# A change to a kernel

A Trainium2 kernel in raw Bass. Each change is traced through the code before it is run; then its result is given, and at the end why.

## The inputs

The reference program's inputs, by name, type and shape:

~~~text
x: float32 [4, 128, 128]
ctx_1024: float32 [4, 2048, 128]
mask_BxSxS2_bk1: bool [4, 128, 2048]
L0_xattn_Wq: float32 [128, 128]
L0_xattn_bq: float32 [128]
L0_xattn_Wk: float32 [128, 128]
L0_xattn_bk: float32 [128]
L0_xattn_Wv: float32 [128, 128]
L0_xattn_bv: float32 [128]
L0_xattn_Wo: float32 [128, 128]
L0_xattn_bo: float32 [128]
L0_attn_rms_w: float32 [128]
L0_attn_in_proj_w: float32 [128, 800]
L0_attn_in_proj_b: float32 [800]
L0_attn_conv_w: float32 [256, 4]
L0_attn_conv_b: float32 [256]
L0_attn_gate_w: float32 [256, 112]
L0_attn_gate_b: float32 [112]
L0_attn_log_dt_scale: float32 [16]
L0_attn_Q_w: float32 [256, 256]
L0_attn_readout_w: float32 [32, 256]
L0_attn_out_w: float32 [256, 128]
L0_attn_gn_w: float32 [256]
L0_attn_gn_b: float32 [256]
L0_attn_D_param: float32 [256]
L0_ffn_kernel: float32 [128, 128]
L0_ffn_bias: float32 [128]
L0_ffn_a: float32 [128, 16]
L0_ffn_b: float32 [16, 128]
~~~

## The kernel

This version passes the check below. Parts that the changes do not touch are left out, as marked.

~~~python
from contextlib import ExitStack
import concourse.bass as bass
from concourse import mybir
ALU = mybir.AluOpType
ACT = mybir.ActivationFunctionType
F32 = mybir.dt.float32
BF16 = mybir.dt.bfloat16
U8 = mybir.dt.uint8
U16 = mybir.dt.uint16
I32 = mybir.dt.int32
AX = mybir.AxisListType
P = 128
NB = 4
S = 128
DM = 128
NK = 2048
H = 16
DH = DM // H
BLK = 512
KT = BLK // P
TOK = NB * S
DI = 256
HD = DI // H
C = 4
NC = S // C
NPAIR = C * (C - 1) // 2
BIG = 1.0e30
SCALE = float(DH) ** -0.5
EPS_LN = 1e-5
EPS_RMS = 1e-6
GN = 16
LN2 = 0.6931471805599453
ONES_PAIR = 1.0 + 0x3F80 / 2.0 ** 23
NBLK = NK // BLK
UNITS = 2 * KT
ALL_MASKED = NB * (NK - BLK) // 2 * 0x0101
K_LEVEL = [0, 1, 2, 0, 1, 0]
Q_LEVEL = [0, 0, 0, 1, 1, 2]
NTERM = len(K_LEVEL)
MROW = NTERM * DH
VEC = {n: i for i, n in enumerate(
    ["bq", "bk", "rms", "xg_b0", "xg_b1", "k_b0", "k_b1", "z_b0", "z_b1", "v_b"]
    + [f"cw{i}{j}" for i in range(2) for j in range(4)]
    + ["cb0", "cb1", "gn_w0", "gn_w1", "gn_b0", "gn_b1", "d0", "d1", "gate_b", "log_dt", "freq", "sgn",
       "eps_ln", "eps_both", "root_shift", "norm_floor", "norm_eps", "one"])}
NVEC = len(VEC)
def perceiver_kernel(nc, x, ctx_t, mask, wq, wk, wv, wo, vec, rows, ident, avg, heads, w_in, w_gate, w_q, w_read,
                     w_out, ffn_w, ffn_at, ffn_b, out):
    ctx = ExitStack()
    with ctx:
        def sb(name, shape, dt=F32):
            return ctx.enter_context(nc.sbuf_tensor(name, shape, dt))
        def pb(name, shape, dt=F32):
            return ctx.enter_context(nc.psum_tensor(name, shape, dt))
        def sem(name):
            return ctx.enter_context(nc.semaphore(name))
        scratch = nc.dram_tensor("scratch", [2 * DI + 2 * H + 9 * H, TOK], F32, kind="Internal").ap()
        ROW_K, ROW_Q, ROW_V, ROW_G = 0, DI, 2 * DI, 2 * DI + 2 * H
        ROW_N = ROW_G + 7 * H
# ... lines 60 to 70 left out
        heads_sb = sb("heads_sb", [P, 2, H])
# ... lines 72 to 83 left out
        mv = sb("mv", [P, NB, 2])
        lnv = sb("lnv", [P, NB])
        rstd = sb("rstd", [P, NB])
        xn = sb("xn", [P, NB, DM])
        xn_t = sb("xn_t", [P, TOK])
        xb = sb("xb", [P, NB, DM])
        q_f = sb("q_f", [P, TOK])
# ... lines 91 to 112 left out
        def chain_view(stack, half):
            flat = stack[:, :, :].rearrange("p h k -> p (h k)").bitcast(F32)
            return flat[:, 2048 * half:2048 * (half + 1)]
# ... lines 116 to 123 left out
        SLOT = C + 1
        NS = (NC + 1) * SLOT
        bank = flat2[:, 0:(HD + 1) * NS].rearrange("p (d n) -> p d n", d=HD + 1)
        bank_c = bank.rearrange("p d (c j) -> p d c j", j=SLOT)
        at = [(HD + 1) * NS]
        def carve(n):
            at[0] += n
            return flat2[:, at[0] - n:at[0]]
# ... lines 132 to 139 left out
        squares = chain_view(k_stack[3], 0).rearrange("p (i t) -> p i t", i=4)
# ... lines 141 to 145 left out
        rq2 = sb("rq2", [P, NB])
# ... lines 147 to 163 left out
        knorm_rows = k_r[0:H, :]
        qnorm_rows = q_split[:, :, :].rearrange("p l t -> p (l t)").bitcast(F32)[0:H, 0:TOK]
        g_rows = q_r[0:7 * H, :]
        v_own, v_swap = v_flat[:, 0:S], v_flat[:, S:2 * S]
        sig_bc, sig_br = pair(v_flat, 1), pair(v_flat, 2)
# ... lines 169 to 175 left out
        T = dict(zip(names, room))
        ab, ee, uu, lnu, corr, sp = (pair(v_flat, 3 + i) for i in range(6))
# ... lines 178 to 185 left out
        gdm = sb("gdm", [P, 8])
        gdv = sb("gdv", [P, 8])
        gln = sb("gln", [P, 8])
        grs = sb("grs", [P, 8])
        gsc = sb("gsc", [P, 8])
        gbi = sb("gbi", [P, 8])
        yn = sigc
# ... lines 193 to 212 left out
        SA = [pb(f"SA{i}", [P, BLK]) for i in range(2)]
        SB = [pb(f"SB{i}", [P, 2, BLK]) for i in range(2)]
        MI = pb("MI", [P, BLK])
        OT = pb("OT", [P, BLK])
# ... lines 217 to 230 left out
        ln_var = sem("ln_var")
# ... lines 232 to 263 left out
        act_done = sem("act_done")
# ... lines 265 to 269 left out
        kp_copied = sem("kp_copied")
        vp_done = sem("vp_done")
        vp_copied = sem("vp_copied")
# ... lines 273 to 295 left out
        c1_done = sem("c1_done")
# ... lines 297 to 301 left out
        gv_done = sem("gv_done")
        grs_done = sem("grs_done")
# ... lines 304 to 319 left out
        mm_g = sem("mm_g")
# ... lines 321 to 332 left out
        g_maskset = sem("g_maskset")
        g_q = sem("g_q")
        bank_set = sem("bank_set")
        norm_copied = sem("norm_copied")
        norm_stored = sem("norm_stored")
        norm_loaded = sem("norm_loaded")
        squared = sem("squared")
        pool_done = sem("pool_done")
        phasors_done = sem("phasors_done")
        prefix_done = sem("prefix_done")
        fades_done = sem("fades_done")
        rq_done = sem("rq_done")
        rk_done = sem("rk_done")
        turn_done = sem("turn_done")
        chunks_done = sem("chunks_done")
        pool_retrieved = sem("pool_retrieved")
        norms_summed = sem("norms_summed")
# ... lines 350 to 354 left out
        dve_post = sem("dve_post")
        def col(name, n=P):
            return vec_sb[0:n, VEC[name]:VEC[name] + 1]
# ... lines 358 to 361 left out
        DVE_CHUNKS = 4
        POOL_CHUNKS = [(0, 8), (8, 8), (16, 8), (24, NC - DVE_CHUNKS - 24)]
# ... lines 364 to 381 left out
        def _(sp):
# ... lines 383 to 435 left out
            for s in range(2):
                sp.dma_start(v_own[64 * s:64 * (s + 1), :], v_src[s]).then_inc(v_loaded, 16)
                sp.dma_start(v_swap[64 * s:64 * (s + 1), :], v_src[1 - s]).then_inc(v_loaded, 16)
            sp.wait_ge(gate_copied, 1)
            sp.dma_start(scratch[ROW_G:ROW_G + 7 * H, :], g_rows).then_inc(g_stored, 16)
            sp.wait_ge(g_stored, 16)
            for s in range(2):
                sp.dma_start(g_ch[64 * s:64 * (s + 1), :, :],
                             scratch[ROW_G:ROW_G + 7 * H, :].rearrange("(h g) (b t) -> b h g t", g=7, b=NB))\
                    .then_inc(g_loaded, 16)
            for rows_of, row, copied, store, load, dst in (
                    (knorm_rows, ROW_N, norm_copied, norm_stored, norm_loaded, T["nk"]),
                    (qnorm_rows, ROW_N + H, norm_copied, norm_stored, norm_loaded, T["nq"])):
                nth = 1 if dst is T["nk"] else 2
                sp.wait_ge(copied, nth)
                sp.dma_start(scratch[row:row + H, :], rows_of).then_inc(store, 16)
                sp.wait_ge(store, 16 * nth)
                for s in range(2):
                    sp.dma_start(dst[64 * s:64 * (s + 1), :],
                                 scratch[row:row + H, :].rearrange("h (b t) -> b h t", b=NB)).then_inc(load, 16)
            sp.wait_ge(qp_copied, 2)
            sp.dma_start(scratch[ROW_Q:ROW_Q + DI, :].rearrange("(i p) t -> p i t", i=2), kq_rows[:, 2:4, :])\
                .then_inc(q_stored, 16)
            sp.wait_ge(q_stored, 16)
            for s in range(2):
                sp.dma_start(q_ch[64 * s:64 * (s + 1), :],
                             scratch[ROW_Q:ROW_Q + DI, :].rearrange("(h d) (b t) -> b h d t", d=HD, b=NB))\
                    .then_inc(q_loaded, 16)
            sp.wait_ge(res_done, 1)
            sp.dma_start(out.rearrange("b s d -> s b d"), res[:, :, :]).then_inc(stored, 16)
            sp.wait_ge(stored, 16)
        @block.gpsimd
        def _(pool):
# ... lines 469 to 490 left out
            G = nc.gpsimd
# ... lines 492 to 508 left out
            def run(ins):
                pool_n[0] += 1
                ins.then_inc(pool_done, 1)
            def settle():
                pool.wait_ge(pool_done, pool_n[0])
            def twist(re, im, dst, src, by, p0, p1):
                run(G.tensor_tensor(p0, src, by[0], ALU.mult))
                run(G.tensor_tensor(p1, src, by[1], ALU.mult))
                settle()
                run(G.tensor_tensor(re(dst), re(p0), im(p1), ALU.subtract))
                run(G.tensor_tensor(im(dst), im(p0), re(p1), ALU.add))
# ... lines 520 to 523 left out
            for r, off in enumerate((1, 2)):
                X, Y = inside[r % 2], inside[1 - r % 2]
# ... lines 526 to 535 left out
            while off < NC:
                X, Y = tot[r % 2], tot[1 - r % 2]
# ... lines 538 to 553 left out
                G.tensor_tensor(bank_c[:, 0:HD, 0:NC, 1 + j], kc[:, :, :, j],
                                fade_to_end.rearrange("p c o -> p o c").to_broadcast([P, HD, NC]), ALU.mult)\
                    .then_inc(bank_set, 1)
            pool.wait_ge(rq_done, 1)
            run(G.tensor_tensor(T["gq"][:, :], T["rq"][:, :], sig_bc[:, 1, :], ALU.mult))
            settle()
            G.tensor_tensor(T["t5"][:, :], T["gq"][:, :], ph[1][:, 0, :], ALU.mult).then_inc(turn_done, 1)
            G.tensor_tensor(T["t6"][:, :], T["gq"][:, :], ph[1][:, 1, :], ALU.mult).then_inc(turn_done, 1)
# ... lines 562 to 570 left out
        def _(act):
# ... lines 572 to 579 left out
            def k_evac(b):
                act.wait_ge(k_done, b + 1)
                src = SB[b // 2][:, b % 2, :]
                nc.scalar.activation(k_f[:, b, :], src, ACT.Identity, bias=col("bk")).then_inc(k_copied, 1)
                nc.scalar.activation(k_split[:, b, 0, :], src, ACT.Identity, bias=col("bk")).then_inc(k_copied, 1)
# ... lines 585 to 600 left out
            def v_evac(b):
                act.wait_ge(v_done, b + 1)
                nc.scalar.activation(v_ones[:, b, :, :, 0:DH],
                                     SB[b // 2][:, b % 2, :].rearrange("p (t h d) -> p t h d", t=KT, h=H), ACT.Copy)\
                    .then_inc(v_copied, 1)
# ... lines 606 to 608 left out
            def m_evac(b):
                act.wait_ge(mT_done, b + 1)
                nc.scalar.activation(m_t[:, b, :], MI[0:3 * H, 0:S // 2].bitcast(BF16), ACT.Copy).then_inc(mT_copied, 1)
            def m_stack(b):
                act.wait_ge(mT_copied, b + 1)
                act.dma_start(q_stack[MROW:MROW + 3, :, S * b:S * (b + 1)], m_t[:, b, :]).then_inc(m_stacked, 16)
# ... lines 615 to 664 left out
            def root_recip(dst, tmp, src, eps, ready, value, done, scale=1.0):
                act.wait_ge(ready, value)
                n = act_n[0] = act_n[0] + 1
                nc.scalar.activation(tmp, src, ACT.Ln, bias=eps, scale=scale).then_inc(act_done, 1)
                act.wait_ge(act_done, n)
                nc.scalar.activation(dst, tmp, ACT.Exp, scale=-0.5).then_inc(done, 1)
# ... lines 671 to 683 left out
            act.wait_ge(vp_done, 1)
            nc.scalar.activation(v_rows, SA[0][0:2 * H, :], ACT.Identity, bias=col("v_b", 2 * H)).then_inc(vp_copied, 1)
            for i in range(2):
                act.wait_ge(conv_done, i + 1)
                nc.scalar.activation(sigc[:, i, :], conv[:, i, :], ACT.Sigmoid).then_inc(sigc_done, 1)
            for i in range(2):
                act.wait_ge(z_done, i + 1)
                nc.scalar.activation(sigz[:, i, :], (SA[1], OT)[i][:, :], ACT.Sigmoid, bias=col(f"z_b{i}"))\
                    .then_inc(sigz_done, 1)
            act.wait_ge(gate_done, 1)
            nc.scalar.activation(g_rows, MI[0:7 * H, :], ACT.Identity, bias=col("gate_b", 7 * H)).then_inc(gate_copied, 1)
            for i in range(2):
                act.wait_ge(qp_done, i + 1)
                nc.scalar.activation(kq_rows[:, 2 + i, :], SB[0][:, i, :], ACT.Copy).then_inc(qp_copied, 1)
            for i, src in enumerate((SB[1][0:H, 0, :], SA[0][0:H, :])):
                act.wait_ge(norms_summed, i + 1)
                nc.scalar.activation((knorm_rows, qnorm_rows)[i], src, ACT.Copy).then_inc(norm_copied, 1)
            act.wait_ge(g_loaded, 32)
            nc.scalar.activation(sig_om[:, :], g_ch[:, 1, :], ACT.Sigmoid, scale=2.0).then_inc(sig_g, 1)
            nc.scalar.activation(sig_bc[:, :, :], g_ch[:, 2:4, :], ACT.Sigmoid).then_inc(sig_g, 1)
            nc.scalar.activation(sig_br[:, :, :], g_ch[:, 5:7, :], ACT.Sigmoid).then_inc(sig_g, 1)
            act.preload_act_table_set("natural_log_exp_and_others")
            nc.scalar.activation(ab[:, :, :], g_ch[:, 0:5:4, :], ACT.Abs).then_inc(abs_done, 1)
            act.wait_ge(abs_done, 1)
            nc.scalar.activation(ee[:, :, :], ab[:, :, :], ACT.Exp, scale=-1.0).then_inc(exp_g, 1)
            nc.scalar.activation(elds[:, :], col("log_dt"), ACT.Exp).then_inc(exp_g, 1)
            act.wait_ge(u_done, 1)
            nc.scalar.activation(lnu[:, :, :], uu[:, :, :], ACT.Ln).then_inc(ln_g, 1)
            def norm_recip(dst, tmp, src):
                nc.scalar.activation(tmp, src, ACT.Ln, scale=2.0 ** 30, bias=col("norm_floor")).then_inc(act_done, 1)
                for func, kw in ((ACT.Exp, dict(scale=0.5, bias=col("root_shift"))), (ACT.Ln, dict(bias=col("norm_eps")))):
                    act_n[0] += 1
                    act.wait_ge(act_done, act_n[0])
                    nc.scalar.activation(tmp, tmp, func, **kw).then_inc(act_done, 1)
                act_n[0] += 1
                act.wait_ge(act_done, act_n[0])
                return nc.scalar.activation(dst, tmp, ACT.Exp, scale=-1.0)
            act.wait_ge(ratio_done, 1)
            nc.scalar.activation(T["lr"][:, :], T["ratio"][:, :], ACT.Ln).then_inc(ln_g, 1)
            act.wait_ge(nsq_done, 1)
            n = act_n[0] = act_n[0] + 1
            nc.scalar.activation(T["lnsq"][:, :], T["nsq"][:, :], ACT.Ln).then_inc(act_done, 1)
            act.wait_ge(act_done, n)
            nc.scalar.activation(T["yy"][:, :], T["lnsq"][:, :], ACT.Exp, scale=-0.5).then_inc(mm_g, 1)
            act.wait_ge(ell_done, 1)
            nc.scalar.activation(T["mm"][:, :], T["ell"][:, :], ACT.Exp).then_inc(mm_g, 1)
            nc.scalar.activation(T["m2"][:, :], T["ell"][:, :], ACT.Exp, scale=2.0).then_inc(mm_g, 1)
            act.wait_ge(norm_loaded, 64)
            norm_recip(T["rk"][:, :], T["lnk"][:, :], T["nk"][:, :]).then_inc(rk_done, 1)
            act.wait_ge(c1_done, 1)
            n = act_n[0] = act_n[0] + 1
            nc.scalar.activation(T["l1"][:, :], T["c1"][:, :], ACT.Ln).then_inc(act_done, 1)
            act.wait_ge(act_done, n)
            nc.scalar.activation(T["rt"][:, :], T["l1"][:, :], ACT.Exp, scale=0.5).then_inc(mm_g, 1)
            act.wait_ge(norm_loaded, 64)
            norm_recip(T["rq"][:, :], T["lnq"][:, :], T["nq"][:, :]).then_inc(rq_done, 1)
            root_recip(grs[:, :], gln[:, :], MI[:, 8:16], col("eps_ln"), gv_done, 1, grs_done)
            for i in range(2):
                act.wait_ge(gbi_done, i + 1)
                for b in range(NB):
                    j = NB * i + b
                    nc.scalar.activation(yn[:, i, S * b:S * (b + 1)], SB[0][:, i, S * b:S * (b + 1)], ACT.Identity,
                                         scale=gsc[:, j:j + 1], bias=gbi[:, j:j + 1]).then_inc(yn_done, 1)
            root_recip(rstd[:, :], lnv[:, :], mv[:, :, 1], col("eps_ln"), ln_var, 3, ln_rstd)
            act.wait_ge(xnT_done, 3)
            nc.scalar.activation(xn_t[:, :], MI[:, :], ACT.Copy).then_inc(xnT_copied, 1)
        @block.vector
        def _(dve):
            count = [0]
            dve_done = dve_early
            def step(ins):
                count[0] += 1
                ins.then_inc(dve_done, 1)
            def link(ins):
                step(ins)
                dve.wait_ge(dve_done, count[0])
            nc.vector.memset(OT[:, :], 0.0).then_inc(ot_zeroed, 1)
            k0_filler = k_stack[0][:, :, :].rearrange("p h k -> p (h k)").bitcast(F32)
            nc.vector.memset(k0_filler[:, 0:1024], ONES_PAIR).then_inc(kst0_filled, 1)
            dve.wait_ge(s_x, 16)
            for b in range(NB):
                step(nc.vector.bn_stats(stats[:, b, :], x_sb[:, b, :]))
            dve.wait_ge(dve_done, count[0])
            for b in range(NB):
                last = nc.vector.bn_aggr(mv[:, b, :], stats[:, b, :])
                if b < NB - 1:
                    step(last)
            last.then_inc(ln_var, 1)
            dve.wait_ge(dve_done, count[0])
            nc.vector.memset(k0_filler[:, 1024:2048], ONES_PAIR).then_inc(kst0_filled, 1)
            dve.wait_ge(ln_rstd, 1)
            for b in range(NB):
                nc.vector.tensor_scalar(xn[:, b, :], x_sb[:, b, :], mv[:, b, 0:1], rstd[:, b:b + 1],
                                        ALU.subtract, ALU.mult).then_inc(xn_ready, 1)
            nc.vector.memset(k0_filler[:, 2048:4096], ONES_PAIR).then_inc(kst0_filled, 1)
            def k_levels(b):
                dve.wait_ge(k_copied, 2 * b + 2)
                link(nc.vector.tensor_tensor(k_r[:, :], k_f[:, b, :], k_split[:, b, 0, :], ALU.subtract))
                link(nc.vector.tensor_copy(k_split[:, b, 1, :], k_r[:, :]))
                nc.vector.tensor_tensor(k_split[:, b, 2, :], k_r[:, :], k_split[:, b, 1, :], ALU.subtract)\
                    .then_inc(k_split_done, 1)
                dve.wait_ge(k_split_done, b + 1)
# ... lines 786 to 795 left out
            def head_max(n):
                b, h = divmod(n, H)
                dve.wait_ge(score_done, n + 1)
                if h == 0:
                    dve.wait_ge(mask_ready, b + 1)
                if n >= 2:
                    dve.wait_ge(max_done, n - 1)
                nc.vector.tensor_tensor_reduce(junk[:, n % 2, :], SA[n % 2][:, :], mask_neg[:, b, :], 1.0, -3.0e38,
                                               ALU.add, ALU.max, mx[:, b, h:h + 1]).then_inc(max_done, 1)
            def negate_max(b):
                dve.wait_ge(max_done, H * (b + 1))
                link(nc.vector.tensor_scalar(mflag[:, :], mx[:, b, :], -0.5 * BIG, 2.0 * BIG, ALU.is_lt, ALU.mult))
                link(nc.vector.scalar_tensor_tensor(mneg[:, :], mx[:, b, :], -1.0, mflag[:, :], ALU.mult, ALU.subtract))
                link(nc.vector.tensor_copy(m_split[:, b, 0:H], mneg[:, :]))
                link(nc.vector.tensor_tensor(mrest[:, :], mneg[:, :], m_split[:, b, 0:H], ALU.subtract))
                link(nc.vector.tensor_copy(m_split[:, b, H:2 * H], mrest[:, :]))
                nc.vector.tensor_tensor(m_split[:, b, 2 * H:3 * H], mrest[:, :], m_split[:, b, H:2 * H], ALU.subtract)\
                    .then_inc(mneg_done, 1)
                dve.wait_ge(mneg_done, b + 1)
            def normalise(b):
                dve.wait_ge(oT_done, b + 1)
                o_v = MI[:, :].rearrange("p (h e) -> p h e", h=H)
                link(nc.vector.reciprocal(rden[:, :].rearrange("p (h e) -> p h e", e=1), o_v[:, :, DH:DH + 1]))
                link(nc.vector.tensor_tensor(attn[:, b % 2, :].rearrange("p (h d) -> p h d", h=H), o_v[:, :, 0:DH],
                                             rden[:, :].rearrange("p (h e) -> p h e", e=1).to_broadcast([P, H, DH]),
                                             ALU.mult))
                nc.vector.tensor_tensor(attn[:, b % 2, :], attn[:, b % 2, :], rows_sb[:, 0, :], ALU.add).then_inc(attn_done, 1)
            def residual(b):
                dve.wait_ge(wo_done, b + 1)
                dve.wait_ge(xb_done, NB)
                nc.vector.tensor_tensor(x1[:, b, :], MI[:, 0:DM], xb[:, b, :], ALU.add).then_inc(x1_done, 1)
# ... lines 827 to 840 left out
            V = nc.vector
# ... lines 842 to 937 left out
            def need(n):
                dve.wait_ge(dve_done, n)
            def run(ins):
                step(ins)
                return count[0]
            def moments(nth):
                for b in range(NB):
                    a = run(V.bn_stats(stats[:, b, :], x_src[:, b, :]))
                need(a)
                for b in range(NB):
                    a = V.bn_aggr(mv[:, b, :], stats[:, b, :])
                    if b < NB - 1:
                        step(a)
                a.then_inc(ln_var, 1)
                dve.wait_ge(ln_var, nth)
            dve.wait_ge(x1_done, NB)
            x_src = x1
            moments(2)
            dve.wait_ge(rms_done, 1)
            for b in range(NB):
                V.tensor_scalar(xr[:, b, :], x1[:, b, :], mv[:, b, 0:1], rq2[:, b:b + 1], ALU.subtract, ALU.mult)\
                    .then_inc(xn_ready, 1)
            dve.wait_ge(ln_rstd, 2)
            for b in range(NB):
                V.tensor_scalar(hn[:, b, :], x1[:, b, :], mv[:, b, 0:1], rstd[:, b:b + 1], ALU.subtract, ALU.mult)\
                    .then_inc(h2_done, 1)
            dve.wait_ge(s_late, 176)
# ... lines 965 to 991 left out
            def tt(o, x0, x1_, op):
                return run(V.tensor_tensor(o, x0, x1_, op))
# ... lines 994 to 1003 left out
            for g, products in enumerate((g0, g1)):
                run(V.tensor_reduce(gv[:, g, :, :].rearrange("p c j -> p (c j)"),
                                    products.rearrange("p d c j -> p (c j) d"), AX.X, ALU.add))
            dve.wait_ge(exp_g, 2)
            V.tensor_scalar(uu[:, :, :], ee[:, :, :], 1.0, None, ALU.add).then_inc(u_done, 1)
            dve.wait_ge(u_done, 1)
            a = run(V.scalar_tensor_tensor(corr[:, :, :], uu[:, :, :], -1.0, ee[:, :, :], ALU.add, ALU.subtract))
# ... lines 1011 to 1035 left out
            b_ = run(V.scalar_tensor_tensor(t("t2"), t("w2"), 4.0, t("n1s"), ALU.mult, ALU.add))
# ... lines 1037 to 1042 left out
            need(b_)
            V.tensor_tensor(t("nsq"), t("t2"), t("flag"), ALU.add).then_inc(nsq_done, 1)
            a = tt(t("t4"), t("n1"), t("flag"), ALU.add)
            dve.wait_ge(ln_g, 2)
            V.scalar_tensor_tensor(t("ell"), t("lr"), 4.0, sig_br[:, 1, :], ALU.mult, ALU.mult).then_inc(ell_done, 1)
            dve.wait_ge(mm_g, 1)
            dve.wait_ge(nsq_done, 1)
            a = tt(t("t5"), t("yy"), t("yy"), ALU.mult)
            need(a)
            a = tt(t("t6"), t("t5"), t("nsq"), ALU.mult)
            need(a)
            a = run(V.tensor_scalar(t("t7"), t("t6"), -0.5, 1.5, ALU.mult, ALU.add))
# ... lines 1055 to 1064 left out
            need(a)
            V.tensor_scalar(t("c1"), t("t1"), 0.0, 1.0e-6, ALU.max, ALU.add).then_inc(c1_done, 1)
            need(b_)
            V.tensor_tensor(m_three, m_pair[:, :, 0:2], mc[:, :, 2:4], ALU.mult).then_inc(fades_done, 1)
            V.tensor_tensor(coef_c[:, :, 0:1], m_pair[:, :, 0:1], m_pair[:, :, 2:3], ALU.mult).then_inc(fades_done, 1)
            dve.wait_ge(rk_done, 1)
            a = tt(t("brk"), sig_br[:, 0, :], t("rk"), ALU.mult)
            need(a)
            a = run(V.scalar_tensor_tensor(t("t3"), t("brk"), -1.0, t("mm"), ALU.mult, ALU.mult))
# ... lines 1074 to 1107 left out
            cosp, sinp = ph[1][:, 0, :], ph[1][:, 1, :]
            dve.wait_ge(v_loaded, 64)
            dve.wait_ge(mm_g, 4)
            a = tt(t("vp"), sig_bc[:, 0, :], t("rt"), ALU.mult)
            need(a)
            tt(t("t4"), t("brk"), t("vp"), ALU.mult)
            dve.wait_ge(prefix_done, 1)
# ... lines 1115 to 1162 left out
            a = run(V.tensor_tensor(gdm[:, :], gdm[:, :], gdm[:, :], ALU.mult))
            need(a)
            V.tensor_tensor(gdv[:, :], gdm[:, :], gmv[:, :, 1], ALU.add).then_inc(gdv_done, 1)
            dve.wait_ge(grs_done, 1)
            for i in range(2):
                a = run(V.tensor_scalar(gsc[:, NB * i:NB * (i + 1)], grs[:, NB * i:NB * (i + 1)], col(f"gn_w{i}"), None, ALU.mult))
            need(a)
            a = run(V.tensor_tensor(gdm[:, :], gmean[:, :], gsc[:, :], ALU.mult))
# ... lines 1171 to 1186 left out
            moments(3)
            a = run(V.tensor_tensor(res[:, :, :], x2[:, :, :],
                                    rows_sb[:, 2:3, :].to_broadcast([P, NB, DM]), ALU.add))
            dve.wait_ge(ln_rstd, 3)
            need(count[0])
            for b in range(NB):
                V.tensor_scalar(xn[:, b, :], x2[:, b, :], mv[:, b, 0:1], rstd[:, b:b + 1], ALU.subtract, ALU.mult)\
                    .then_inc(xn_ready, 1)
# ... lines 1195 to 1198 left out
        def _(pe):
            def k_project(b):
                pe.wait_ge(s_ctx[min(b, 1)], 16)
                nc.tensor.matmul(SB[b // 2][:, b % 2, :], wk_sb[:, :], ctx_sb[:, b, :], start=True, stop=True)\
                    .then_inc(k_done, 1)
            def v_project(b, dst):
                for t in range(KT):
                    last = nc.tensor.matmul(dst[:, P * t:P * (t + 1)], ctx_sb[:, b, P * t:P * (t + 1)], wv_sb[:, :],
                                            start=True, stop=True)
                last.then_inc(v_done, 1)
# ... lines 1209 to 1225 left out
            def score(n):
                b, h = divmod(n, H)
                if h == 0:
                    pe.wait_ge(k_stacked[b], 16 * NTERM)
                if n == 0:
                    pe.wait_ge(q_stacked, 16 * (NTERM // 2))
                    pe.wait_ge(q_stacked_lo, 16 * (NTERM // 2))
                if n >= 2:
                    pe.wait_ge(max_done, n - 1)
                nc.tensor.matmul(SA[n % 2][:, :], q_stack[:, h, S * b:S * (b + 1)], k_stack[b][:, h, :],
                                 start=True, stop=True).then_inc(score_done, 1)
            def turn_max(b):
                pe.wait_ge(mneg_done, b + 1)
                if b >= 2:
                    pe.wait_ge(x1_done, b - 1)
                if b == 0:
                    pe.wait_ge(xnT_copied, 1)
                nc.tensor.transpose(MI[0:3 * H, 0:S // 2].bitcast(BF16), m_split[:, b, :], id_bf[:, :]).then_inc(mT_done, 1)
# ... lines 1244 to 1291 left out
            def turn_out(b):
                pe.wait_ge(o_copied, b + 1)
                if b >= 1:
                    pe.wait_ge(x1_done, b)
                pe.wait_ge(mT_copied, b + 1)
                for g in range(4):
                    last = nc.tensor.transpose(MI[:, S * g:S * (g + 1)], o_sb[:, b % 2, S * g:S * (g + 1)], id_sb[:, :])
                last.then_inc(oT_done, 1)
            def turn_attn(b):
                pe.wait_ge(attn_done, b + 1)
                nc.tensor.transpose(MI[:, 0:S], attn[:, b % 2, :], id_sb[:, :]).then_inc(aT_done, 1)
            def project_out(b):
                pe.wait_ge(aT_copied, b + 1)
                pe.wait_ge(s_wo, 16)
                nc.tensor.matmul(MI[:, 0:DM], attn_t[:, b % 2, :], wo_sb[:, :], start=True, stop=True).then_inc(wo_done, 1)
            MM = nc.tensor.matmul
# ... lines 1308 to 1331 left out
                def values(u):
                    t, half = divmod(u, 2)
                    pe.wait_ge(unit_exp, n * UNITS + u + 1)
                    for i in range(8):
                        g, j = divmod(8 * half + i, 4)
                        last = MM(OT[32 * j:32 * j + DH + 1, S * g:S * (g + 1)], v_ones[:, 0, t, 8 * half + i, :],
                                  probs[:, u % 2, i, :], start=(t == 0 and g == 0), stop=(t == KT - 1),
                                  skip_group_check=True)
                    last.then_inc(unit_pv, 1)
# ... lines 1341 to 1402 left out
            for i in range(2):
                MM(SB[0][:, i, :], w_in_sb[:, DI + P * i:DI + P * (i + 1)], xr_t[:, :], start=True, stop=True).then_inc(xg_done, 1)
            for i in range(2):
                MM(SB[1][:, i, :], w_in_sb[:, 2 * DI + P * i:2 * DI + P * (i + 1)], xr_t[:, :], start=True, stop=True)\
                    .then_inc(kp_done, 1)
            MM(SA[0][0:2 * H, :], w_in_sb[:, 3 * DI:3 * DI + 2 * H], xr_t[:, :], start=True, stop=True).then_inc(vp_done, 1)
            MM(SA[1][:, :], w_in_sb[:, 0:P], xr_t[:, :], start=True, stop=True).then_inc(z_done, 1)
            MM(OT[:, :], w_in_sb[:, P:2 * P], xr_t[:, :], start=True, stop=True).then_inc(z_done, 1)
            for i in range(2):
                pe.wait_ge(xc_done, i + 1)
                last = MM(MI[0:7 * H, :], w_gate_sb[:, i, :], xc[:, i, :], start=(i == 0), stop=(i == 1))
            last.then_inc(gate_done, 1)
            pe.wait_ge(xg_copied, 2)
            for o in range(2):
                for i in range(2):
                    last = MM(SB[0][:, o, :], w_q_sb[:, i, P * o:P * (o + 1)], xc[:, i, :], start=(i == 0), stop=(i == 1))
                last.then_inc(qp_done, 1)
            for g in range(2):
                for i in range(2):
                    pe.wait_ge(squared, 2 * g + i + 1)
                    pe.wait_ge(kp_copied, 2)
                    pe.wait_ge(vp_copied, 1)
                    last = MM((SB[1][0:H, 0, :], SA[0][0:H, :])[g], heads_sb[:, i, :], squares[:, 2 * g + i, :], start=(i == 0),
                              stop=(i == 1))
                last.then_inc(norms_summed, 1)
            MM(SB[1][:, 1, 0:DM], fat_sb[:, :], fb_sb[:, :], start=True, stop=True).then_inc(ab_mm_done, 1)
            pe.wait_ge(parts_done, 2)
            pe.wait_ge(wrs_done, 1)
# ... lines 1431 to 1455 left out
INPUTS = ["x", "ctx_t", "mask", "wq", "wk", "wv", "wo", "vec", "rows", "ident", "avg", "heads", "w_in", "w_gate", "w_q",
          "w_read", "w_out", "ffn_w", "ffn_at", "ffn_b"]
def kernel(**inputs):
# ... lines 1459 to 1464 left out
    def put(name, v):
        cols[name][:v.shape[0], 0] = v
# ... lines 1467 to 1483 left out
    put("log_dt", np.tile(a["L0_attn_log_dt_scale"], 8))
    put("freq", np.tile((f32(1.0) / f32(10000.0) ** (np.arange(H, dtype=f32) / f32(H))).astype(f32), 8))
    put("sgn", np.repeat(np.array([-1.0, 1.0], f32), 64))
    put("eps_ln", np.full(P, EPS_LN, f32))
    put("eps_both", np.full(P, EPS_LN * EPS_RMS, f32))
    put("norm_floor", np.full(P, 1.0e-28 * 2.0 ** 30, f32))
    put("norm_eps", np.full(P, 1.0e-6, f32))
    put("one", np.ones(P, f32))
    put("root_shift", np.full(P, -15 * LN2, f32))
# ... lines 1493 to 1519 left out
    aps = [nc.dram_tensor(f"in_{k}", v.shape, mybir.dt.from_np(v.dtype), kind="ExternalInput").ap()
           for k, v in arrays.items()]
    out = nc.dram_tensor("out", (NB, S, DM), F32, kind="ExternalOutput").ap()
# ... lines 1523 to 1526 left out
~~~

## The check

Each version is built for the chip and then run in the instruction-level simulator with its race detector on. The run must end, and the outputs must be finite and agree with the reference within bounds. A version can fail by a data race, a semaphore race, a deadlock, NaN or inf, wrong values, a read of memory that it has not written, or a refusal by the build. The simulator fills memory that was never written with NaN and refuses most reads of bytes that still belong to an earlier tile. The race detector takes semaphore waits and drains, with what follows from them, as order. Queue order serves between TensorE's matmuls and transposes, except in the row-tile case below; on another engine it does not order a compute instruction's write after an earlier compute instruction's read, whatever the distance. It also counts as data races, when nothing orders them, two engines on one PSUM bank and 32-partition quadrant, reads included; two matmuls from different row tiles of one tiling mode into one bank and quadrant; and two Pool instructions in which different Q7 cores both read or both write the same 16 partitions, the cores being counted from each operand's start partition. A wait on an engine's compute instruction covers its earlier compute instructions. Most reads of SBUF or PSUM bytes last written under another tensor's name are refused, padding included.

## Change 1, to the kernel above

~~~diff
--- before.py
+++ after.py
@@ -42,7 +42,7 @@
     ["bq", "bk", "rms", "xg_b0", "xg_b1", "k_b0", "k_b1", "z_b0", "z_b1", "v_b"]
     + [f"cw{i}{j}" for i in range(2) for j in range(4)]
     + ["cb0", "cb1", "gn_w0", "gn_w1", "gn_b0", "gn_b1", "d0", "d1", "gate_b", "log_dt", "freq", "sgn",
-       "eps_ln", "eps_both", "root_shift", "norm_floor", "norm_eps", "one"])}
+       "eps_ln", "eps_both", "root_shift", "root_back", "norm_floor", "norm_eps", "one"])}
 NVEC = len(VEC)
 def perceiver_kernel(nc, x, ctx_t, mask, wq, wk, wv, wo, vec, rows, ident, avg, heads, w_in, w_gate, w_q, w_read,
                      w_out, ffn_w, ffn_at, ffn_b, out):
@@ -84,6 +84,10 @@
         mv = sb("mv", [P, NB, 2])
         lnv = sb("lnv", [P, NB])
         rstd = sb("rstd", [P, NB])
+        var_eps = sb("var_eps", [P, NB])
+        var_both = sb("var_both", [P, NB])
+        newton = sb("newton", [P, NB])
+        newton8 = sb("newton8", [P, 8])
         xn = sb("xn", [P, NB, DM])
         xn_t = sb("xn_t", [P, TOK])
         xb = sb("xb", [P, NB, DM])
@@ -186,6 +190,7 @@
         gdm = sb("gdm", [P, 8])
         gdv = sb("gdv", [P, 8])
         gln = sb("gln", [P, 8])
+        gln2 = sb("gln2", [P, 8])
         grs = sb("grs", [P, 8])
         gsc = sb("gsc", [P, 8])
         gbi = sb("gbi", [P, 8])
@@ -333,6 +338,10 @@
         g_maskset = sem("g_maskset")
         g_q = sem("g_q")
         bank_set = sem("bank_set")
+        gve_done = sem("gve_done")
+        knorm_loaded = sem("knorm_loaded")
+        kroot_done = sem("kroot_done")
+        qnorm_done = sem("qnorm_done")
         norm_copied = sem("norm_copied")
         norm_stored = sem("norm_stored")
         norm_loaded = sem("norm_loaded")
@@ -342,7 +351,6 @@
         prefix_done = sem("prefix_done")
         fades_done = sem("fades_done")
         rq_done = sem("rq_done")
-        rk_done = sem("rk_done")
         turn_done = sem("turn_done")
         chunks_done = sem("chunks_done")
         pool_retrieved = sem("pool_retrieved")
@@ -436,6 +444,12 @@
             for s in range(2):
                 sp.dma_start(v_own[64 * s:64 * (s + 1), :], v_src[s]).then_inc(v_loaded, 16)
                 sp.dma_start(v_swap[64 * s:64 * (s + 1), :], v_src[1 - s]).then_inc(v_loaded, 16)
+            sp.wait_ge(norm_copied, 1)
+            sp.dma_start(scratch[ROW_N:ROW_N + H, :], knorm_rows).then_inc(norm_stored, 16)
+            sp.wait_ge(norm_stored, 16)
+            for s in range(2):
+                sp.dma_start(T["nk"][64 * s:64 * (s + 1), :],
+                             scratch[ROW_N:ROW_N + H, :].rearrange("h (b t) -> b h t", b=NB)).then_inc(knorm_loaded, 16)
             sp.wait_ge(gate_copied, 1)
             sp.dma_start(scratch[ROW_G:ROW_G + 7 * H, :], g_rows).then_inc(g_stored, 16)
             sp.wait_ge(g_stored, 16)
@@ -443,16 +457,6 @@
                 sp.dma_start(g_ch[64 * s:64 * (s + 1), :, :],
                              scratch[ROW_G:ROW_G + 7 * H, :].rearrange("(h g) (b t) -> b h g t", g=7, b=NB))\
                     .then_inc(g_loaded, 16)
-            for rows_of, row, copied, store, load, dst in (
-                    (knorm_rows, ROW_N, norm_copied, norm_stored, norm_loaded, T["nk"]),
-                    (qnorm_rows, ROW_N + H, norm_copied, norm_stored, norm_loaded, T["nq"])):
-                nth = 1 if dst is T["nk"] else 2
-                sp.wait_ge(copied, nth)
-                sp.dma_start(scratch[row:row + H, :], rows_of).then_inc(store, 16)
-                sp.wait_ge(store, 16 * nth)
-                for s in range(2):
-                    sp.dma_start(dst[64 * s:64 * (s + 1), :],
-                                 scratch[row:row + H, :].rearrange("h (b t) -> b h t", b=NB)).then_inc(load, 16)
             sp.wait_ge(qp_copied, 2)
             sp.dma_start(scratch[ROW_Q:ROW_Q + DI, :].rearrange("(i p) t -> p i t", i=2), kq_rows[:, 2:4, :])\
                 .then_inc(q_stored, 16)
@@ -461,6 +465,12 @@
                 sp.dma_start(q_ch[64 * s:64 * (s + 1), :],
                              scratch[ROW_Q:ROW_Q + DI, :].rearrange("(h d) (b t) -> b h d t", d=HD, b=NB))\
                     .then_inc(q_loaded, 16)
+            sp.wait_ge(norm_copied, 2)
+            sp.dma_start(scratch[ROW_N + H:ROW_N + 2 * H, :], qnorm_rows).then_inc(norm_stored, 16)
+            sp.wait_ge(norm_stored, 32)
+            for s in range(2):
+                sp.dma_start(T["nq"][64 * s:64 * (s + 1), :],
+                             scratch[ROW_N + H:ROW_N + 2 * H, :].rearrange("h (b t) -> b h t", b=NB)).then_inc(norm_loaded, 16)
             sp.wait_ge(res_done, 1)
             sp.dma_start(out.rearrange("b s d -> s b d"), res[:, :, :]).then_inc(stored, 16)
             sp.wait_ge(stored, 16)
@@ -554,7 +564,22 @@
                 G.tensor_tensor(bank_c[:, 0:HD, 0:NC, 1 + j], kc[:, :, :, j],
                                 fade_to_end.rearrange("p c o -> p o c").to_broadcast([P, HD, NC]), ALU.mult)\
                     .then_inc(bank_set, 1)
+            def product(dst, x0, x1_):
+                run(G.tensor_tensor(T[dst][:, :], T[x0][:, :], T[x1_][:, :], ALU.mult))
+                settle()
             pool.wait_ge(rq_done, 1)
+            product("t7", "nq", "nrq")
+            product("t7", "t7", "nrq")
+            run(G.tensor_scalar(T["t7"][:, :], T["t7"][:, :], -0.5, 1.5, ALU.mult, ALU.add))
+            settle()
+            product("nrq", "nrq", "t7")
+            product("r2", "nq", "nrq")
+            G.tensor_scalar(T["r2"][:, :], T["r2"][:, :], 1.0e-6, 0.0, ALU.add, ALU.add).then_inc(qnorm_done, 1)
+            pool.wait_ge(rq_done, 2)
+            product("t7", "rq", "r2")
+            run(G.tensor_scalar(T["t7"][:, :], T["t7"][:, :], -1.0, 2.0, ALU.mult, ALU.add))
+            settle()
+            product("rq", "rq", "t7")
             run(G.tensor_tensor(T["gq"][:, :], T["rq"][:, :], sig_bc[:, 1, :], ALU.mult))
             settle()
             G.tensor_tensor(T["t5"][:, :], T["gq"][:, :], ph[1][:, 0, :], ALU.mult).then_inc(turn_done, 1)
@@ -690,14 +715,24 @@
                 act.wait_ge(z_done, i + 1)
                 nc.scalar.activation(sigz[:, i, :], (SA[1], OT)[i][:, :], ACT.Sigmoid, bias=col(f"z_b{i}"))\
                     .then_inc(sigz_done, 1)
+            def root_of_norm(y, tmp, src):
+                nc.scalar.activation(tmp, src, ACT.Ln, scale=2.0 ** 30, bias=col("norm_floor")).then_inc(act_done, 1)
+                act_n[0] += 1
+                act.wait_ge(act_done, act_n[0])
+                return nc.scalar.activation(y, tmp, ACT.Exp, scale=-0.5, bias=col("root_back"))
+            act.wait_ge(norms_summed, 1)
+            nc.scalar.activation(knorm_rows, SB[1][0:H, 0, :], ACT.Copy).then_inc(norm_copied, 1)
             act.wait_ge(gate_done, 1)
             nc.scalar.activation(g_rows, MI[0:7 * H, :], ACT.Identity, bias=col("gate_b", 7 * H)).then_inc(gate_copied, 1)
             for i in range(2):
                 act.wait_ge(qp_done, i + 1)
                 nc.scalar.activation(kq_rows[:, 2 + i, :], SB[0][:, i, :], ACT.Copy).then_inc(qp_copied, 1)
-            for i, src in enumerate((SB[1][0:H, 0, :], SA[0][0:H, :])):
-                act.wait_ge(norms_summed, i + 1)
-                nc.scalar.activation((knorm_rows, qnorm_rows)[i], src, ACT.Copy).then_inc(norm_copied, 1)
+            act.preload_act_table_set("natural_log_exp_and_others")
+            act.wait_ge(knorm_loaded, 32)
+            root_of_norm(T["nrm"][:, :], T["lnk"][:, :], T["nk"][:, :]).then_inc(kroot_done, 1)
+            act.preload_act_table_set("sigmoid_and_others")
+            act.wait_ge(norms_summed, 2)
+            nc.scalar.activation(qnorm_rows, SA[0][0:H, :], ACT.Copy).then_inc(norm_copied, 1)
             act.wait_ge(g_loaded, 32)
             nc.scalar.activation(sig_om[:, :], g_ch[:, 1, :], ACT.Sigmoid, scale=2.0).then_inc(sig_g, 1)
             nc.scalar.activation(sig_bc[:, :, :], g_ch[:, 2:4, :], ACT.Sigmoid).then_inc(sig_g, 1)
@@ -707,37 +742,33 @@
             act.wait_ge(abs_done, 1)
             nc.scalar.activation(ee[:, :, :], ab[:, :, :], ACT.Exp, scale=-1.0).then_inc(exp_g, 1)
             nc.scalar.activation(elds[:, :], col("log_dt"), ACT.Exp).then_inc(exp_g, 1)
+            act.preload_act_table_set("natural_log")
             act.wait_ge(u_done, 1)
             nc.scalar.activation(lnu[:, :, :], uu[:, :, :], ACT.Ln).then_inc(ln_g, 1)
-            def norm_recip(dst, tmp, src):
-                nc.scalar.activation(tmp, src, ACT.Ln, scale=2.0 ** 30, bias=col("norm_floor")).then_inc(act_done, 1)
-                for func, kw in ((ACT.Exp, dict(scale=0.5, bias=col("root_shift"))), (ACT.Ln, dict(bias=col("norm_eps")))):
-                    act_n[0] += 1
-                    act.wait_ge(act_done, act_n[0])
-                    nc.scalar.activation(tmp, tmp, func, **kw).then_inc(act_done, 1)
-                act_n[0] += 1
-                act.wait_ge(act_done, act_n[0])
-                return nc.scalar.activation(dst, tmp, ACT.Exp, scale=-1.0)
             act.wait_ge(ratio_done, 1)
             nc.scalar.activation(T["lr"][:, :], T["ratio"][:, :], ACT.Ln).then_inc(ln_g, 1)
             act.wait_ge(nsq_done, 1)
             n = act_n[0] = act_n[0] + 1
             nc.scalar.activation(T["lnsq"][:, :], T["nsq"][:, :], ACT.Ln).then_inc(act_done, 1)
-            act.wait_ge(act_done, n)
-            nc.scalar.activation(T["yy"][:, :], T["lnsq"][:, :], ACT.Exp, scale=-0.5).then_inc(mm_g, 1)
+            act.preload_act_table_set("natural_log_exp_and_others")
             act.wait_ge(ell_done, 1)
             nc.scalar.activation(T["mm"][:, :], T["ell"][:, :], ACT.Exp).then_inc(mm_g, 1)
             nc.scalar.activation(T["m2"][:, :], T["ell"][:, :], ACT.Exp, scale=2.0).then_inc(mm_g, 1)
-            act.wait_ge(norm_loaded, 64)
-            norm_recip(T["rk"][:, :], T["lnk"][:, :], T["nk"][:, :]).then_inc(rk_done, 1)
+            act.wait_ge(act_done, n)
+            nc.scalar.activation(T["yy"][:, :], T["lnsq"][:, :], ACT.Exp, scale=-0.5).then_inc(mm_g, 1)
             act.wait_ge(c1_done, 1)
             n = act_n[0] = act_n[0] + 1
             nc.scalar.activation(T["l1"][:, :], T["c1"][:, :], ACT.Ln).then_inc(act_done, 1)
             act.wait_ge(act_done, n)
-            nc.scalar.activation(T["rt"][:, :], T["l1"][:, :], ACT.Exp, scale=0.5).then_inc(mm_g, 1)
-            act.wait_ge(norm_loaded, 64)
-            norm_recip(T["rq"][:, :], T["lnq"][:, :], T["nq"][:, :]).then_inc(rq_done, 1)
-            root_recip(grs[:, :], gln[:, :], MI[:, 8:16], col("eps_ln"), gv_done, 1, grs_done)
+            nc.scalar.activation(T["rt"][:, :], T["l1"][:, :], ACT.Exp, scale=-0.5).then_inc(mm_g, 1)
+            act.wait_ge(norm_loaded, 32)
+            root_of_norm(T["nrq"][:, :], T["lnq"][:, :], T["nq"][:, :]).then_inc(rq_done, 1)
+            act.wait_ge(qnorm_done, 1)
+            n = act_n[0] = act_n[0] + 1
+            nc.scalar.activation(T["lnq"][:, :], T["r2"][:, :], ACT.Ln).then_inc(act_done, 1)
+            act.wait_ge(act_done, n)
+            nc.scalar.activation(T["rq"][:, :], T["lnq"][:, :], ACT.Exp, scale=-1.0).then_inc(rq_done, 1)
+            root_recip(grs[:, :], gln[:, :], gln2[:, :], 0.0, gve_done, 1, grs_done)
             for i in range(2):
                 act.wait_ge(gbi_done, i + 1)
                 for b in range(NB):
@@ -757,6 +788,11 @@
             def link(ins):
                 step(ins)
                 dve.wait_ge(dve_done, count[0])
+            def sharpen(y, x, tmp):
+                dve.wait_ge(dve_done, count[0])
+                link(nc.vector.tensor_tensor(tmp, x, y, ALU.mult))
+                link(nc.vector.scalar_tensor_tensor(tmp, tmp, -0.5, y, ALU.mult, ALU.mult))
+                link(nc.vector.scalar_tensor_tensor(y, tmp, 1.5, y, ALU.add, ALU.mult))
             nc.vector.memset(OT[:, :], 0.0).then_inc(ot_zeroed, 1)
             k0_filler = k_stack[0][:, :, :].rearrange("p h k -> p (h k)").bitcast(F32)
             nc.vector.memset(k0_filler[:, 0:1024], ONES_PAIR).then_inc(kst0_filled, 1)
@@ -771,7 +807,10 @@
             last.then_inc(ln_var, 1)
             dve.wait_ge(dve_done, count[0])
             nc.vector.memset(k0_filler[:, 1024:2048], ONES_PAIR).then_inc(kst0_filled, 1)
+            dve.wait_ge(ln_var, 1)
+            step(nc.vector.tensor_scalar(var_eps[:, :], mv[:, :, 1], EPS_LN, None, ALU.add))
             dve.wait_ge(ln_rstd, 1)
+            sharpen(rstd[:, :], var_eps[:, :], newton[:, :])
             for b in range(NB):
                 nc.vector.tensor_scalar(xn[:, b, :], x_sb[:, b, :], mv[:, b, 0:1], rstd[:, b:b + 1],
                                         ALU.subtract, ALU.mult).then_inc(xn_ready, 1)
@@ -953,11 +992,15 @@
             dve.wait_ge(x1_done, NB)
             x_src = x1
             moments(2)
+            run(V.tensor_scalar(var_both[:, :], mv[:, :, 1], 1.0 + EPS_RMS, EPS_LN * EPS_RMS, ALU.mult, ALU.add))
+            run(V.tensor_scalar(var_eps[:, :], mv[:, :, 1], EPS_LN, None, ALU.add))
             dve.wait_ge(rms_done, 1)
+            sharpen(rq2[:, :], var_both[:, :], newton[:, :])
             for b in range(NB):
                 V.tensor_scalar(xr[:, b, :], x1[:, b, :], mv[:, b, 0:1], rq2[:, b:b + 1], ALU.subtract, ALU.mult)\
                     .then_inc(xn_ready, 1)
             dve.wait_ge(ln_rstd, 2)
+            sharpen(rstd[:, :], var_eps[:, :], newton[:, :])
             for b in range(NB):
                 V.tensor_scalar(hn[:, b, :], x1[:, b, :], mv[:, b, 0:1], rstd[:, b:b + 1], ALU.subtract, ALU.mult)\
                     .then_inc(h2_done, 1)
@@ -1004,6 +1047,12 @@
             for g, products in enumerate((g0, g1)):
                 run(V.tensor_reduce(gv[:, g, :, :].rearrange("p c j -> p (c j)"),
                                     products.rearrange("p d c j -> p (c j) d"), AX.X, ALU.add))
+            dve.wait_ge(knorm_loaded, 32)
+            dve.wait_ge(kroot_done, 1)
+            sharpen(t("nrm"), t("nk"), t("t2"))
+            link(V.tensor_tensor(t("t2"), t("nk"), t("nrm"), ALU.mult))
+            link(V.tensor_scalar(t("t2"), t("t2"), 1.0e-6, None, ALU.add))
+            run(V.reciprocal(t("rk"), t("t2")))
             dve.wait_ge(exp_g, 2)
             V.tensor_scalar(uu[:, :, :], ee[:, :, :], 1.0, None, ALU.add).then_inc(u_done, 1)
             dve.wait_ge(u_done, 1)
@@ -1045,7 +1094,7 @@
             a = tt(t("t4"), t("n1"), t("flag"), ALU.add)
             dve.wait_ge(ln_g, 2)
             V.scalar_tensor_tensor(t("ell"), t("lr"), 4.0, sig_br[:, 1, :], ALU.mult, ALU.mult).then_inc(ell_done, 1)
-            dve.wait_ge(mm_g, 1)
+            dve.wait_ge(mm_g, 3)
             dve.wait_ge(nsq_done, 1)
             a = tt(t("t5"), t("yy"), t("yy"), ALU.mult)
             need(a)
@@ -1067,7 +1116,6 @@
             need(b_)
             V.tensor_tensor(m_three, m_pair[:, :, 0:2], mc[:, :, 2:4], ALU.mult).then_inc(fades_done, 1)
             V.tensor_tensor(coef_c[:, :, 0:1], m_pair[:, :, 0:1], m_pair[:, :, 2:3], ALU.mult).then_inc(fades_done, 1)
-            dve.wait_ge(rk_done, 1)
             a = tt(t("brk"), sig_br[:, 0, :], t("rk"), ALU.mult)
             need(a)
             a = run(V.scalar_tensor_tensor(t("t3"), t("brk"), -1.0, t("mm"), ALU.mult, ALU.mult))
@@ -1108,7 +1156,10 @@
             cosp, sinp = ph[1][:, 0, :], ph[1][:, 1, :]
             dve.wait_ge(v_loaded, 64)
             dve.wait_ge(mm_g, 4)
-            a = tt(t("vp"), sig_bc[:, 0, :], t("rt"), ALU.mult)
+            dve.wait_ge(c1_done, 1)
+            sharpen(t("rt"), t("c1"), t("t2"))
+            link(V.tensor_tensor(t("t2"), t("rt"), t("c1"), ALU.mult))
+            a = tt(t("vp"), sig_bc[:, 0, :], t("t2"), ALU.mult)
             need(a)
             tt(t("t4"), t("brk"), t("vp"), ALU.mult)
             dve.wait_ge(prefix_done, 1)
@@ -1163,7 +1214,11 @@
             a = run(V.tensor_tensor(gdm[:, :], gdm[:, :], gdm[:, :], ALU.mult))
             need(a)
             V.tensor_tensor(gdv[:, :], gdm[:, :], gmv[:, :, 1], ALU.add).then_inc(gdv_done, 1)
+            dve.wait_ge(gv_done, 1)
+            V.tensor_scalar(gln2[:, :], MI[:, 8:16], EPS_LN, None, ALU.add).then_inc(gve_done, 1)
+            dve.wait_ge(gve_done, 1)
             dve.wait_ge(grs_done, 1)
+            sharpen(grs[:, :], gln2[:, :], newton8[:, :])
             for i in range(2):
                 a = run(V.tensor_scalar(gsc[:, NB * i:NB * (i + 1)], grs[:, NB * i:NB * (i + 1)], col(f"gn_w{i}"), None, ALU.mult))
             need(a)
@@ -1187,7 +1242,9 @@
             moments(3)
             a = run(V.tensor_tensor(res[:, :, :], x2[:, :, :],
                                     rows_sb[:, 2:3, :].to_broadcast([P, NB, DM]), ALU.add))
+            run(V.tensor_scalar(var_eps[:, :], mv[:, :, 1], EPS_LN, None, ALU.add))
             dve.wait_ge(ln_rstd, 3)
+            sharpen(rstd[:, :], var_eps[:, :], newton[:, :])
             need(count[0])
             for b in range(NB):
                 V.tensor_scalar(xn[:, b, :], x2[:, b, :], mv[:, b, 0:1], rstd[:, b:b + 1], ALU.subtract, ALU.mult)\
@@ -1409,6 +1466,11 @@
             MM(SA[1][:, :], w_in_sb[:, 0:P], xr_t[:, :], start=True, stop=True).then_inc(z_done, 1)
             MM(OT[:, :], w_in_sb[:, P:2 * P], xr_t[:, :], start=True, stop=True).then_inc(z_done, 1)
             for i in range(2):
+                pe.wait_ge(squared, 0 + i + 1)
+                pe.wait_ge(kp_copied, 2)
+                last = MM(SB[1][0:H, 0, :], heads_sb[:, i, :], squares[:, 0 + i, :], start=(i == 0), stop=(i == 1))
+            last.then_inc(norms_summed, 1)
+            for i in range(2):
                 pe.wait_ge(xc_done, i + 1)
                 last = MM(MI[0:7 * H, :], w_gate_sb[:, i, :], xc[:, i, :], start=(i == 0), stop=(i == 1))
             last.then_inc(gate_done, 1)
@@ -1417,14 +1479,11 @@
                 for i in range(2):
                     last = MM(SB[0][:, o, :], w_q_sb[:, i, P * o:P * (o + 1)], xc[:, i, :], start=(i == 0), stop=(i == 1))
                 last.then_inc(qp_done, 1)
-            for g in range(2):
-                for i in range(2):
-                    pe.wait_ge(squared, 2 * g + i + 1)
-                    pe.wait_ge(kp_copied, 2)
-                    pe.wait_ge(vp_copied, 1)
-                    last = MM((SB[1][0:H, 0, :], SA[0][0:H, :])[g], heads_sb[:, i, :], squares[:, 2 * g + i, :], start=(i == 0),
-                              stop=(i == 1))
-                last.then_inc(norms_summed, 1)
+            for i in range(2):
+                pe.wait_ge(squared, 2 + i + 1)
+                pe.wait_ge(vp_copied, 1)
+                last = MM(SA[0][0:H, :], heads_sb[:, i, :], squares[:, 2 + i, :], start=(i == 0), stop=(i == 1))
+            last.then_inc(norms_summed, 1)
             MM(SB[1][:, 1, 0:DM], fat_sb[:, :], fb_sb[:, :], start=True, stop=True).then_inc(ab_mm_done, 1)
             pe.wait_ge(parts_done, 2)
             pe.wait_ge(wrs_done, 1)
@@ -1486,6 +1545,7 @@
     put("sgn", np.repeat(np.array([-1.0, 1.0], f32), 64))
     put("eps_ln", np.full(P, EPS_LN, f32))
     put("eps_both", np.full(P, EPS_LN * EPS_RMS, f32))
+    put("root_back", np.full(P, 15 * LN2, f32))
     put("norm_floor", np.full(P, 1.0e-28 * 2.0 ** 30, f32))
     put("norm_eps", np.full(P, 1.0e-6, f32))
     put("one", np.ones(P, f32))
~~~

### Trace

1. Hunks in order.
- `VEC` gains `root_back`; the host `put` fills it with `15 * LN2`.
- New SBUF tensors `var_eps`, `var_both`, `newton` [P,4], `newton8`, `gln2` [P,8].
- New semaphores `gve_done`, `knorm_loaded`, `kroot_done`, `qnorm_done`; `rk_done` removed.
- SP: the k-norm round trip moves before the gate one and increments `knorm_loaded`; the q-norm round trip moves after the `q_ch` loads.
- Pool: Newton steps on `T["t7"]`, `nrq`, `r2`, `rq`; `rq_done` now counts to 2.
- ACT: `root_of_norm`, earlier `knorm_rows` copy, table preloads, `yy` after `mm` and `m2`, `rt` scale -0.5, `root_recip` reads `gln2`.
- DVE: `sharpen` on `rstd`, `rq2`, `nrm`, `rt`, `grs`; `rk` by `reciprocal`; `mm_g` wait 1 becomes 3.
- PE: the k-norm matmuls move before the gate matmuls.

2. Names. `T["nrm"]`, `T["nrq"]`, `T["r2"]` need entries in `names`, which is left out and untouched by the diff; not judged. The set name `"natural_log"` is not among those in the Trainium skill, page "ScalarE: Activation LUTs", whose table is a partial list. Space growth is under 200 bytes per partition, and four semaphores minus one.

3. Cycles. PE waits `squared >= 1, 2` before the gate matmuls. The producer of `squared` is left out. SP order: `norm_copied` 1, `gate_copied` 1, `qp_copied` 2, `norm_copied` 2. ACT produces them in the same order: `knorm_rows` copy, `g_rows`, `kq_rows`, then waits `knorm_loaded >= 32`, which SP issued before its gate wait. `g_loaded` needs only `gate_copied` and SP's waits ahead of it. `norm_loaded >= 32` needs `norm_copied` 2, given earlier on ACT. Pool waits `rq_done` 1, gives `qnorm_done`, ACT gives `rq_done` 2. The printed lines form no cycle.

4. Counts. `norm_stored`: 16, then 32, with a wait between. `knorm_loaded` and `norm_loaded`: two DMAs each, waited at 32, the full count. `mm_g`: `mm` 1, `m2` 2, `yy` 3, `rt` 4; DVE waits 3 before reading `yy` and 4 before `rt`. `norms_summed`: k group 1, q group 2, both on TensorE. Each wait names the intended increment.

5. Arithmetic. `sharpen` forms tmp = -0.5·x·y², then y = (tmp + 1.5)·y, the Newton step for 1/√x. `root_of_norm`: exp(-0.5·ln(2^30·x + floor) + 15·ln2) = 2^-15·2^15/√x. `rk` = 1/(x·y + 1e-6), equal to the old 1/(√x + 1e-6). `rt·c1` = √c1. Pool's second step is rq·(2 − rq·r2). At `nk` = 0, y is about 1e14 and x·y = 0, finite. Values agree with the old formulas.

6. `sharpen` ordering on `rstd`. First use: `dve.wait_ge(ln_var, 1)` covers `bn_aggr`; `sharpen` opens with `dve.wait_ge(dve_done, count[0])`, covering the `var_eps` write; each `link` settles. Second use: DVE rewrites `var_eps` after reads that were linked. ACT's write of `rstd` at trips 2 and 3 follows `ln_var` 2 and 3, incremented by a DVE instruction later than the linked `sharpen` writes. That closes it. `nc.vector` steps use `dve_done`, reassigned in left-out lines, with the same `count`.

7. `rk` read without `rk_done`. `run(V.reciprocal(t("rk"), t("t2")))` is a DVE instruction; `dve.wait_ge(u_done, 1)` follows on a later DVE instruction, which covers it. The read in `tt(t("brk"), ...)` and the later write of `t2` by `b_` are ordered by that line.

8. `gln2` and `MI`. DVE reads `MI[:, 8:16]` after `gv_done`, ACT now reads only `gln2` after `gve_done`, DVE waits `gve_done` and `grs_done` before `sharpen`. ACT no longer touches that bank there. Ordered. A float `0.0` bias is an immediate, which the ScalarE page allows.

9. PSUM `SB[1]` bank 0. PE writes after `kp_copied >= 2`. ACT reads after `norms_summed >= 1`. `SB[1][:, 1, 0:DM]` is the other bank. The q group keeps `vp_copied`. Ordered.

10. Aliases of the moved rows. `knorm_rows = k_r[0:H, :]`, `g_rows = q_r[...]`, `qnorm_rows` in `q_split`: earlier users finished before `x1_done`, from which `xr_t` and the matmuls follow. `T["nk"]` is now loaded earlier, after `norm_copied >= 1` and ahead of the `gate_copied` wait. It lives in `room`, whose storage is left out; not judged.

11. Pool against DVE on `T["t7"]`. Pool writes `t7` from `pool.wait_ge(rq_done, 1)` on. DVE writes `t("t7")` after `mm_g >= 3`, and its reader precedes `c1_done`, by the look of the chain to `need(a)`. ACT waits `c1_done` before `l1`, then increments `rq_done` 1, so those DVE uses are ordered before Pool's first write. After `c1_done` DVE runs on with no wait on Pool until `prefix_done`, which Pool increments before this block. Whether lines 1074 to 1107 or 1115 on use `t7`, `r2` or `nrq` is left out. The passing code has Pool write `t5` and `t6` after `rq_done`, with the same ordering, so those two are free after `c1_done`; for `t7` nothing printed says so.

12. ACT rewrite of `T["lnq"]`. `root_of_norm` reads `lnq` in its Exp, which increments `rq_done`; Pool waits on it, gives `qnorm_done`, ACT waits on that before the Ln that rewrites `lnq`. The chain closes the write after read. Pool's write of `nrq` follows `rq_done` 1; ACT reads `r2` after `qnorm_done`.

13. Pool on its own. `G.tensor_scalar(T["r2"]...)` increments `qnorm_done`, not `pool_done`. `product("t7", "rq", "r2")` reads `r2` after `rq_done >= 2`, which follows ACT's wait on `qnorm_done`. Every `product` settles. All operands start at partition 0, so each Q7 core keeps its own 16 partitions, as the Trainium skill, page "GPSIMD Engine Reference", maps them. The earlier `bank_set` instructions are not settled before the first `product`, but they touch `bank_c`, `kc` and the fade.

14. DVE `t2` reuse. In the k-norm block `t2` is written after `sharpen`'s opening wait over all counted steps. In the `rt` block: `V.tensor_tensor(t("nsq"), t("t2"), ...)` read `t2` and `dve.wait_ge(nsq_done, 1)` covers it. `tt(t("vp"), ..., t("t2"))` is followed by `need(a)`. If lines 1055 to 1107 keep a value in `t2` for later use, it is overwritten; left out. DVE's write of `rt` follows `mm_g >= 4`. ACT's `l1` read of `c1` and DVE's read are both SBUF reads.

15. `yy` reorder. `act.wait_ge(act_done, n)` precedes the Exp on `lnsq`, with `n` unchanged by `mm` and `m2`. DVE gives `ell_done` before waiting `mm_g >= 3`, so ACT is not blocked.

16. Weighing. No printed line shows a certain fault. Open risks, all but the set name in left-out lines: a DVE use of `t7`, `r2`, `nrq` or `nrm` beside the new writes (a race), the early `T["nk"]` load or `nrm` write onto aliased storage, the new producer order around `squared`, and the set name. The riskiest new access is Pool's write of `T["t7"]`, closed against the printed DVE uses by `act.wait_ge(c1_done, 1)` ahead of `rq_done`. The forecast is a pass, with a data race the likeliest alternative.

Verdict before the run: it passes the check (chance of passing: 52 in 100).

### Result

The version passed the check.

## Why change 1 passed

A near version failed with a data race:

~~~text
PsumBankConflict: PSUM bank conflict (core 0): Activation READ(MI) and the earlier DVE READ(MI) both use PSUM bank 6, partitions 0-31, and nothing orders them: the earlier instruction is DVE instruction #693 and engine Activation is only synchronized with DVE instructions through #692.
Prior Instruction I-1971 : DVE TensorScalarPtr wait:S[gv_done]>=1 out=[dt.float32@gln2_set:[[8, 128], [1, 8]]] in=[dt.float32@MI_set+8:[[512, 128], [1, 8]], 0.00001] op0=AluOpType.add reverse0=False op1=AluOpType.bypass reverse1=False apply_transpose=False is_tensor_scalar_addr=False is_scalar_tensor_tensor=False is_tensor_tensor_scan=False negate_second_output=False  update:S[dve_post]++1
[cut]
~~~

From that version to this one:

~~~diff
--- before.py
+++ after.py
@@ -339,4 +339,5 @@
         g_q = sem("g_q")
         bank_set = sem("bank_set")
+        gve_done = sem("gve_done")
         knorm_loaded = sem("knorm_loaded")
         kroot_done = sem("kroot_done")
@@ -768,5 +769,5 @@
             act.wait_ge(act_done, n)
             nc.scalar.activation(T["rq"][:, :], T["lnq"][:, :], ACT.Exp, scale=-1.0).then_inc(rq_done, 1)
-            root_recip(grs[:, :], gln[:, :], MI[:, 8:16], col("eps_ln"), gv_done, 1, grs_done)
+            root_recip(grs[:, :], gln[:, :], gln2[:, :], 0.0, gve_done, 1, grs_done)
             for i in range(2):
                 act.wait_ge(gbi_done, i + 1)
@@ -1215,5 +1216,6 @@
             V.tensor_tensor(gdv[:, :], gdm[:, :], gmv[:, :, 1], ALU.add).then_inc(gdv_done, 1)
             dve.wait_ge(gv_done, 1)
-            run(V.tensor_scalar(gln2[:, :], MI[:, 8:16], EPS_LN, None, ALU.add))
+            V.tensor_scalar(gln2[:, :], MI[:, 8:16], EPS_LN, None, ALU.add).then_inc(gve_done, 1)
+            dve.wait_ge(gve_done, 1)
             dve.wait_ge(grs_done, 1)
             sharpen(grs[:, :], gln2[:, :], newton8[:, :])
~~~

The change gave VectorE a new read of PSUM: `V.tensor_scalar(gln2[:, :], MI[:, 8:16], EPS_LN, None, ALU.add)`. In the original kernel ScalarE read those columns in `root_recip(..., MI[:, 8:16], col("eps_ln"), gv_done, 1, grs_done)`, with no printed VectorE read beside it.

The near version kept both reads, each waiting only on `gv_done`, so nothing ordered one against the other. Its message names I-1971, the VectorE instruction that writes `gln2` from `MI_set+8` under `gv_done >= 1`, and a ScalarE read of `MI` in bank 6, partitions 0-31. That read is likely the Ln in `root_recip`; its line is cut.

The rule is in the Trainium skill, page "PSUM — Partial Sum Buffer": two engines on one bank and quadrant collide, reads against reads included, and colliding readers mostly get wrong data. The message agrees with it.

The passing version removes the second reader. `root_recip(grs[:, :], gln[:, :], gln2[:, :], 0.0, gve_done, 1, grs_done)` reads SBUF, and its wait on `gve_done` orders that read after VectorE's write. ScalarE's later copy from `MI`, under `xnT_done`, comes after the same wait. `dve.wait_ge(gve_done, 1)` covers `sharpen`'s read of `gln2`, which `count` no longer includes. Behaviour on the chip: not run.

The trace in hindsight. The forecast was right. Step 8 decided it: VectorE reads `MI[:, 8:16]` and ScalarE reads `gln2` after `gve_done`. Step 16 ranked Pool's write of `T["t7"]` as riskiest; the near version failed at `MI` instead.

Step 8's "ACT no longer touches that bank there" is true of `root_recip` alone and left the later `xn_t` copy from `MI` unchecked.

Steps 2, 3, 6, 10, 11 and 14 rested on left-out lines; step 11's "by the look of the chain" was a guess. The result settles these in the simulator: the three `T` names and `"natural_log"` build, `squared` forms no cycle, and `t7`, `t2` and `T["nk"]` raised no race or wrong value.

To carry over. When a change adds a PSUM read on a second engine, list the other engines' accesses to that bank and quadrant, reads included; a shared wait on the producer does not order two readers against each other.
